# A change to a kernel

A Trainium2 kernel in raw Bass. Each change is traced through the code before it is run; then its result is given, and at the end why.

## The inputs

From the reference program:

~~~python
kernel_name = 'mk_adj_ffn_d4_adj_256_16a8cf'
~~~

The reference program's inputs, by name, type and shape:

~~~text
x: float32 [2708, 256]
adj: float32 [2708, 2708]
L0_gnn_W: float32 [256, 512]
L0_ffn_router_w: float32 [32, 256]
L0_ffn_router_b: float32 [32]
L0_ffn_W1: float32 [32, 256, 64]
L0_ffn_b1: float32 [32, 64]
L0_ffn_W2: float32 [32, 64, 256]
L0_ffn_b2: float32 [32, 256]
L1_gnn_W1: float32 [256, 256]
L1_gnn_b1: float32 [256]
L1_gnn_W2: float32 [256, 256]
L1_gnn_b2: float32 [256]
L1_gnn_W3: float32 [256, 256]
L1_gnn_b3: float32 [256]
L1_gnn_g1: float32 [256]
L1_gnn_be1: float32 [256]
L1_gnn_g2: float32 [256]
L1_gnn_be2: float32 [256]
L1_gnn_g3: float32 [256]
L1_gnn_be3: float32 [256]
L1_ffn_gate_w: float32 [256, 8]
L1_ffn_gate_b: float32 [8]
L1_ffn_W1: float32 [8, 256, 512]
L1_ffn_b1: float32 [8, 512]
L1_ffn_W2: float32 [8, 512, 256]
L1_ffn_b2: float32 [8, 256]
L2_gnn_W_proj: float32 [256, 256]
L2_gnn_b_proj: float32 [256]
L2_gnn_W_gcn: float32 [256, 256]
L2_gnn_b_gcn: float32 [256]
L2_ffn_Wg: float32 [256, 8]
L2_ffn_bg: float32 [8]
L2_ffn_bias: float32 [8]
L2_ffn_W1: float32 [8, 256, 512]
L2_ffn_b1: float32 [8, 512]
L2_ffn_W2: float32 [8, 512, 256]
L2_ffn_b2: float32 [8, 256]
L3_gnn_Wm: float32 [256, 256]
L3_gnn_al: float32 [64]
L3_gnn_ar: float32 [64]
L3_ffn_sW1: float32 [256, 256]
L3_ffn_sb1: float32 [256]
L3_ffn_sW2: float32 [256, 128]
L3_ffn_sb2: float32 [128]
L3_ffn_sW3: float32 [128, 256]
L3_ffn_sb3: float32 [256]
L3_ffn_eW1: float32 [4, 256, 128]
L3_ffn_eb1: float32 [4, 128]
L3_ffn_eW2: float32 [4, 128, 64]
L3_ffn_eb2: float32 [4, 64]
L3_ffn_eW3: float32 [4, 64, 256]
L3_ffn_eb3: float32 [4, 256]
L3_ffn_gW: float32 [256, 4]
L3_ffn_gb: float32 [4]
~~~

## The kernel

This version passes the check below. Parts that the changes do not touch are left out, as marked.

~~~python
from contextlib import ExitStack
import numpy as np
import concourse.bass as bass
from concourse import mybir
F32 = mybir.dt.float32
F16 = mybir.dt.float16
ALU = mybir.AluOpType
ACT = mybir.ActivationFunctionType
AX = mybir.AxisListType
N = 2708
D = 256
P = 128
KT = -(-N // P)
NP = KT * P
# ... lines 15 to 23 left out
HEADS, HF = 4, 64
THIRD = 2 * CW
# ... lines 26 to 29 left out
E0, H0 = 32, 64
E1, H1 = 8, 512
E3 = 4
GROUP = {E0: P, E1: 2 * P}
GROUPS = {E0: expert_groups(E0, 1, GROUP[E0]), E1: expert_groups(E1, 2, GROUP[E1])}
PER = {E0: 4, E1: 8}
WORDS = {E: -(-GROUPS[E] // PER[E]) for E in GROUPS}
TILES = {E: GROUPS[E] * GROUP[E] // P for E in GROUPS}
JMAX = max(TILES.values())
_COLS = {}
# ... lines 40 to 54 left out
WB = WL // 4
# ... lines 56 to 58 left out
ST = 512
SLOT = KT * P
HS = D + 2
def build(nc, io):
    ctx = ExitStack()
    with ctx:
# ... lines 65 to 70 left out
        XX = sb("XX", [P, KT * D])
        R2 = sb("R2", [P, KT * (HS + D) // 2])
        BIG = sb("BIG", [P, 7 * SLOT + 2048])
# ... lines 74 to 77 left out
        XH = XX[:, 0:NP].bitcast(F16).rearrange("p (f n) -> p f n", f=FT)
        XL = XX[:, NP:2 * NP].bitcast(F16).rearrange("p (f n) -> p f n", f=FT)
# ... lines 80 to 103 left out
        WH = sb("WH", [P, WL], F16)
# ... lines 105 to 116 left out
        iota = sb("iota", [1, JMAX])
# ... lines 118 to 123 left out
        lane16 = sb("lane16", [P, P], F16)
        tile16 = sb("tile16", [P, JMAX], F16)
# ... lines 126 to 128 left out
        padbig = sb("padbig", [P, 1])
# ... lines 130 to 136 left out
        eid = sb("eid", [1, JMAX], I32)
        degs = sb("degs", [P, KT])
        dinv = sb("dinv", [P, KT])
        dtmp = sb("dtmp", [P, 2, KT])
        sm = sb("sm", [P, 4, KT, 1])
# ... lines 142 to 158 left out
        last = nc.dram_tensor("last_split", (2, P, W3U), F16).ap()
# ... lines 160 to 164 left out
        LG = KT * E0
        rt = R2[:, 7 * LG:7 * LG + 4 * E0].rearrange("p (i e) -> p i e", i=4)
        rti = R2[:, 7 * LG + 4 * E0:7 * LG + 6 * E0].bitcast(I32).rearrange("p (i e) -> p i e", i=2)
        rt2 = R2[0:1, 7 * LG + 6 * E0:7 * LG + 6 * E0 + JMAX + 2].rearrange("p (j o) -> p j o", o=1)
        packed = R2[0:1, 7 * LG + 6 * E0 + JMAX + 2:7 * LG + 6 * E0 + 2 * JMAX + 2].rearrange("p (j o) -> p j o", o=1)
# ... lines 170 to 173 left out
        def work(at, n, dt=F32):
# ... lines 175 to 195 left out
        class Stage:
            def __init__(self, kind, **totals):
                self.kind, self.base = kind, {}
                for n, total in totals.items():
                    key = (kind, n)
                    if key not in sems:
                        sems[key], counts[key] = sem(f"{kind}_{n}"), 0
                    self.base[n] = counts[key]
                    counts[key] += total
                self.totals = totals
            def __getitem__(self, n):
                return sems[self.kind, n]
            def at(self, n):
                return self.base[n]
            def end(self, n):
                return self[n], self.base[n] + self.totals[n]
            def wait(self, eng, n, count):
                if count > 0:
                    eng.wait_ge(self[n], self.base[n] + count)
# ... lines 215 to 222 left out
        def after(eng, *stages):
            for st in stages:
                for s, v in st.done:
                    eng.wait_ge(s, v)
# ... lines 227 to 275 left out
        class Weights:
# ... lines 277 to 281 left out
            def at(self, b):
# ... lines 283 to 294 left out
            def pool(self, pool):
                for b in range(self.n):
                    m = self.base + b
                    pool.wait_ge(WS["hi"], m + 1)
                    pool.tensor_tensor(self.lo[:, self.at(b)], wstage[:, m % 4, 0:self.width], self.hi[:, self.at(b)],
                                       ALU.subtract).then_inc(WS["lo"], 1)
        def fsplit(n):
            return BIG[:, 0:n // 2].bitcast(F16), BIG[:, n // 2:n].bitcast(F16)
        class FromMemory:
            def __init__(self, i, hi, lo, n):
                self.i, self.parts, self.n, self.done = i, (hi, lo), n, []
            def sp(self, sp, sem):
                for c in range(4):
                    at = slice(c * self.n // 4, (c + 1) * self.n // 4)
# ... lines 309 to 312 left out
            def pool(self, pool):
                pass
        class LaterWeights:
            N = 4 * E1 * H1 // ST
            GROUPS = N // 2
# ... lines 318 to 326 left out
            def at(b):
# ... lines 328 to 330 left out
            def parts(self, b):
                return later[1, :, :, self.at(b)] if b < self.N else last[:, :, self.at(b - self.N)]
# ... lines 333 to 345 left out
            def high(self, act, s, g):
# ... lines 347 to 350 left out
            def low(self, pool):
# ... lines 352 to 356 left out
        NF = {0: 4 * E0 * H0, 1: 4 * E1 * H1, 2: 4 * E1 * H1}
        W = {0: Weights(io["w0"], WH, WLo, 4, WB)}
        F = {0: Weights(io["f0"], *fsplit(NF[0]), NF[0] // ST, ST)}
        W[1] = Weights(io["w1"], WH, WLo, 4, WB)
# ... lines 361 to 376 left out
        def newton(v, q, n, last=True):
# ... lines 378 to 495 left out
            def pool(self, pool):
                W[0].pool(pool)
            def dve(self, v, beside):
                s = self.st
                const_first(v)
                for i in range(PR + 5):
                    k = None
                    j = i - 5
                    if 0 <= j < PR:
                        b = 4 + 2 * (j % 2)
                        s.wait(v, "hh", j + 1)
                        v.tensor_tensor(x[:, pair(j), :], x[:, pair(j), :], ps[:, b:b + 2, 0:D], ALU.add).then_inc(s["xa"], 1)
                        v.tensor_tensor(HAl[:, pair(j), :], ps[:, b:b + 2, D:2 * D], HAh[:, pair(j), 0:D], ALU.subtract)\
                         .then_inc(s["hl"], 1)
                    if i < PR:
                        s.wait(v, "xe", i + 1)
                        for a in range(2):
                            k = stats(v, x[:, 2 * i + a, :], 2 * (i % 3) + a)
                    if 0 <= i - 3 < PR:
                        low_half(v, s, i - 3, (i - 3) % 2)
                    if i < PR:
                        aggregates(v, s, i, k)
                    if 0 <= i - 1 < PR:
                        scales(v, s, i - 1)
                    if i >= 8 and i < 16:
                        beside.early_low(v, (i - 8) // 2, i % 2)
# ... lines 522 to 529 left out
            def pool(self, pool):
                s = self.st
                after(pool, self.route, self.experts, W[1])
                for t in range(KT):
                    if t >= 4:
                        s.wait(pool, "ta", (t - 4) // 2 + 1)
                    pool.indirect_dma_start(yg1[:, t % 4, :], None, ys_dram[0:TILES[E0] * P, :],
                                            bass.IndirectOffsetOnAxis(ap=posu[:, 0, t:t + 1], axis=0)).then_inc(s[f"g{t % 4}"], 16)
# ... lines 538 to 630 left out
        class C1:
            GR = -(-PR // 2)
# ... lines 633 to 646 left out
            def pool(self, pool):
                s = self.st
                after(pool, *self.before)
                for i in range(PR):
                    s.wait(pool, "ag", i + 1)
                    root_pool(pool, 2 * (i % 3), 2, s)
# ... lines 653 to 846 left out
            def dve(self, v):
                s = self.st
                after(v, self.experts)
                for i in range(PR + 3):
                    if i < PR:
                        take_two(v, s, i)
                    j = i - 3
                    if 0 <= j < PR:
                        s.wait(v, "xh", j + 1)
                        v.tensor_tensor(self.columns(XL, j), self.tile(2 + j % 2), self.columns(XH, j), ALU.subtract)\
                         .then_inc(s["xl"], 1)
                    if i < PR:
                        s.wait(v, "ta", i + 1)
                        for a in range(2):
                            k = stats(v, x[:, 2 * i + a, :], 2 * (i % 3) + a)
                        aggregates(v, s, i, k)
                    if 0 <= i - 1 < PR:
                        scales(v, s, i - 1)
                s.wait(v, "xl", PR)
                for z in (XH, XL):
                    v.memset(z[:, :, N:NP], 0.0).then_inc(s["pz"], 1)
# ... lines 868 to 871 left out
        class Rows:
# ... lines 873 to 903 left out
            def high(self, act, s, t, turned):
# ... lines 905 to 912 left out
            def low(self, v, s, t):
# ... lines 914 to 939 left out
            def pool(self, pool):
                zero_tail(pool, self.st)
# ... lines 942 to 1037 left out
        class P1:
# ... lines 1039 to 1147 left out
            def act(self, act):
# ... lines 1149 to 1158 left out
                def high(m):
# ... lines 1160 to 1200 left out
            def pool(self, pool):
                LATER.low(pool)
            def dve(self, v):
# ... lines 1204 to 1234 left out
                for m in range(2 * KT):
# ... lines 1236 to 1244 left out
                    v.wait_ge(dv.sem, dv.inc(newton(v, q, 1, last=False)))
# ... lines 1246 to 1248 left out
                    v.tensor_tensor(row[:, m % 3, D:2 * D], nrow[:, t, :], row[:, m % 3, 0:D], ALU.subtract).then_inc(s["xl"], 1)
# ... lines 1250 to 1255 left out
                for t in range(KT + 1):
# ... lines 1257 to 1265 left out
                    if t < KT:
                        s.wait(v, "le", 2 * KT + 2 * t + 1)
                        v.wait_ge(dv.sem, dv.inc(newton(v, q, 1, last=False)))
# ... lines 1269 to 1277 left out
        class P2:
# ... lines 1279 to 1321 left out
            def pool(self, pool):
                s = self.st
                for t in range(KT + 1):
                    if t >= 1:
                        s.wait(pool, "ag", t)
                        root_pool(pool, (t - 1) % 4, 1, s)
                    if t == KT - 5:
                        zero_tail(pool, s)
# ... lines 1330 to 1358 left out
            def dve(self, v):
                s, rows = self.st, self.rows
                def split(t):
                    s.wait(v, "hi", t + 1)
                    v.tensor_tensor(pslot(t % 4)[:, 1], aslot(4 + t % 3), pslot(t % 4)[:, 0], ALU.subtract).then_inc(s["lo"], 1)
# ... lines 1364 to 1368 left out
                for t in range(KT + 2):
# ... lines 1370 to 1382 left out
                    if t >= 2:
                        rows.low(v, s, t - 2)
                    if t == 4:
                        rows.bias_out(v, s)
        class Route:
            def __init__(self, i, E, kind, prod):
# ... lines 1389 to 1400 stand in the diff
                for s, v in self.prod.freed:
                    sp.wait_ge(s, v)
                if self.i:
                    F[self.i].sp(sp, self.st["sel"])
# ... lines 1405 to 1408 left out
                else:
                    b2 = io["b2"][0:self.E, self.i * D:(self.i + 1) * D].rearrange("(o e) d -> o e d", o=1)
                    sp.dma_start(b2rows.rearrange("p (e d) -> p e d", d=D), b2.to_broadcast([P, self.E, D])).then_inc(self.st["sel"], 16)
                after(sp, self.prod)
                W[self.i + 1].sp(sp)
            def pool(self, pool):
                F[self.i].pool(pool)
            def pe(self, pe):
                s, E = self.st, self.E
                s.wait(pe, "mk", 1)
# ... lines 1419 to 1421 left out
                mm.then_inc(s["rk"], 1)
                for b in range(2):
                    pe.matmul(ps[:, 2 + b, 0:n], lt[:, :], m[:, b * n:(b + 1) * n], start=True, stop=False)
                    for t in range(KT - 1 if b else PR - 1):
                        a = max(t + 1, b * PR)
                        k = (b + 1) * PR - a
                        mm = pe.matmul(ps[:, 2 + b, n - k * E:n].rearrange("p (t e) -> p t e", e=E), one2[:, :],
# ... lines 1429 to 1439 stand in the diff
                return XX[:, 0:self.A * KT * P // 2].bitcast(F16).rearrange("p (q c) -> p q c", c=P)
            def T(self):
                return tval[:, 0:self.A * KT * 2 * self.J].rearrange("p (q j) -> p q j", j=2 * self.J)
            def T1(self):
                n = self.A * KT * self.J
                return XX[:, 2 * KT * P // 2:2 * KT * P // 2 + n // 2].bitcast(F16).rearrange("p (q j) -> p q j", j=self.J)
            def act(self, act):
# ... lines 1447 to 1449 left out
                ahead = {"argmax": 0, "softmax": 0, "top2": 16}[self.kind]
# ... lines 1451 to 1457 stand in the diff
                F[self.i].act(act, ahead)
                after(act, self.prod)
                W[self.i + 1].act(act)
            def dve(self, v):
                s, E, A, J = self.st, self.E, self.A, self.J
                shape = [P, KT, E]
                def link(op):
                    v.wait_ge(dv.sem, dv.inc(op))
                for z, n in self.prod.ready:
                    v.wait_ge(z, n)
                L, M, K1, F1, C, upto, K = (self.view(i) for i in (0, 1, 2, 4, 5, 3, 2))
                hk = PR
                for b in range(2):
                    op = v.tensor_tensor(L[:, b * hk:(b + 1) * hk, :], ps[:, 6 + b, 0:hk * E].rearrange("p (t e) -> p t e", e=E),
                                         gbias[:, 0:E].rearrange("p (o e) -> p o e", o=1).to_broadcast([P, hk, E]), ALU.add)
# ... lines 1473 to 1480 stand in the diff
                    link(v.tensor_tensor(onehot, K1, bc(sm[:, 2, :, :]), ALU.is_equal))
                m1, m2 = sm[:, 0, :, :], sm[:, 1, :, :]
                if self.kind == "argmax":
                    first_max(L, m1, C)
# ... lines 1485 to 1497 stand in the diff
                        ex = sm[:, 3, :, :]
                        link(v.tensor_tensor(ex, m2, m1, ALU.subtract))
                        v.sem_inc(s["a"], 1)
# ... lines 1501 to 1509 left out
                if A == 2:
                    v.tensor_tensor(m16, C, F1, ALU.add).then_inc(s["mk"], 1)
                else:
                    v.tensor_copy(m16, C).then_inc(s["mk"], 1)
# ... lines 1514 to 1521 left out
                s.wait(v, "rk", 1)
# ... lines 1523 to 1526 left out
                ends = scan(tiles, rt[:, 1, 0:E], rt[:, 2, 0:E], E, lambda z, i, j: z[:, i:j])
                first = rt[:, 3, 0:E]
                link(v.tensor_tensor(first, ends, tiles, ALU.subtract))
                s.wait(v, "rk", 2)
# ... lines 1531 to 1540 left out
                v.tensor_scalar(posl[:, 0:A, :], posu[:, 0:A, :], 7, None, ALU.logical_shift_right)
                link(v.tensor_scalar(posu[:, 0:A, :], posu[:, 0:A, :], P - 1, None, ALU.bitwise_and))
                high, low = (hl16[:, i, 0:A * KT] for i in range(2))
                v.tensor_copy(high, posl[:, 0:A, :].rearrange("p a t -> p (a t)"))
# ... lines 1545 to 1572 stand in the diff
                link(v.tensor_tensor(a, a, ps[:, 0, 0:J], ALU.add))
                if A == 1:
                    v.tensor_scalar(idxg[:, 0:J], a, 0.0, None, ALU.max).then_inc(s["ix"], 1)
                    v.tensor_scalar(posu[:, 0, :], posf[:, 0, :], float(J * P - 1), None, ALU.min).then_inc(s["cw"], 1)
                    return
# ... lines 1578 to 1583 stand in the diff
            def __init__(self, prod):
                self.st = Stage("deg", d=1, r=1, ok=1)
                self.done = [self.st.end("ok")]
            def pool(self, pool):
                self.st.wait(pool, "d", 1)
                pool.tensor_tensor(dinv[:, :], degs[:, :], mhalf[:, 0:1].to_broadcast([P, KT]), ALU.pow).then_inc(self.st["r"], 1)
            def dve(self, v):
                s = self.st
                v.scalar_tensor_tensor(degs[:, KT - 1:KT], padbig[:, :], 1.0 / 16384, degs[:, KT - 1:KT], ALU.mult, ALU.add)\
                 .then_inc(s["d"], 1)
                s.wait(v, "r", 1)
                v.wait_ge(dv.sem, dv.inc(v.tensor_tensor(dtmp[:, 0, :], degs[:, :], dinv[:, :], ALU.mult)))
                k = dv.inc(v.scalar_tensor_tensor(dtmp[:, 1, :], dtmp[:, 0, :], -0.5, dinv[:, :], ALU.mult, ALU.mult))
                v.wait_ge(dv.sem, k)
                v.scalar_tensor_tensor(dinv[:, :], dtmp[:, 1, :], 1.5, dinv[:, :], ALU.add, ALU.mult).then_inc(s["ok"], 1)
        class Many:
# ... lines 1600 to 1603 left out
            def pool(self, pool):
                self.st.wait(pool, "mx", 1)
                pool.partition_all_reduce(many_f[:, 1:2], many_f[:, 0:1], P, bass.bass_isa.ReduceOp.max).then_inc(self.st["ar"], 1)
            def dve(self, v):
                s = self.st
                for z, n in self.prod.counted:
                    v.wait_ge(z, n)
                v.tensor_reduce(many_f[:, 0:1], cnt[:, :], AX.X, ALU.max).then_inc(s["mx"], 1)
            def answer(self, v):
                s = self.st
                s.wait(v, "ar", 1)
                v.wait_ge(dv.sem, dv.inc(v.tensor_scalar(many_f[:, 2:3], many_f[:, 1:2], float(TOPK_ROWS), None, ALU.is_gt)))
                v.tensor_copy(many[:, :], many_f[0:1, 2:3]).then_inc(s["ok"], 1)
        def with_bias(v, s, e, out, both, done):
# ... lines 1618 to 1625 stand in the diff
                w = w // E ** i
            return w % E if i < PER[E] - 1 else w
        class Experts0:
            def __init__(self, hid, b1, func, route):
# ... lines 1630 to 1635 left out
            def sp(self, sp):
                s = self.st
# ... lines 1638 to 1643 stand in the diff
                    pool.wait_ge(z, n)
                after(pool, self.route.prod)
                def gather(j):
                    if j >= 4:
# ... lines 1648 to 1666 stand in the diff
                    s.wait(pe, "xf", j - 1)
                    for i in range(4):
# ... lines 1669 to 1682 left out
                def result(j):
# ... lines 1684 to 1689 left out
                    sel = selE[:, dyn(e[j], P)]
                    pe.matmul(ps[:, 4 + u, 0:D], sel, b2h[:, 0, :], start=False, stop=False)
# ... lines 1692 to 1697 stand in the diff
                for j in range(J):
                    if j + 3 < J:
# ... lines 1700 to 1709 stand in the diff
                    s.wait(act, "hm", j - 1)
                    act.activation(xf[:, u, :, :].rearrange("p i n -> p (i n)"), ps[:, u, 0:D].bitcast(F16), ACT.Copy)\
                       .then_inc(s["xf"], 1)
                def hidden(j):
# ... lines 1714 to 1719 left out
                    s.wait(act, "ha", j + 1)
                    s.wait(act, "ym", j - 1)
# ... lines 1722 to 1727 stand in the diff
                for j in range(J):
                    if j + 3 < J:
# ... lines 1730 to 1735 stand in the diff
                    u = j % 2
                    s.wait(v, "hi", j + 1)
                    v.tensor_tensor(hl[:, u, 0:1, :], hact[:, u, 0:1, :], hh[:, u, 0:1, :], ALU.subtract).then_inc(s["lo"], 1)
                for j in range(2):
                    low(j)
                for j in range(J):
                    if j + 2 < J:
                        low(j + 2)
                    s.wait(v, "ym", j + 1)
                    if j >= 4:
                        s.wait(v, f"w{j % 4}", 16 * (j // 4))
                    v.tensor_reduce(yo[:, j % 4, :], ps[:, 4 + j % 2, :].rearrange("p (h d) -> p d h", h=2), AX.X, ALU.add)\
                     .then_inc(s["yo"], 1)
        class Experts:
            HT = H1 // P
            def __init__(self, i, b1, func, route):
                self.i, self.J, self.Q = i, TILES[E1], GROUPS[E1]
                J, Q = self.J, self.Q
# ... lines 1754 to 1789 left out
            def pool(self, pool):
                s, Q = self.st, self.Q
                for z, n in self.route.indexed:
                    pool.wait_ge(z, n)
                after(pool, self.route.prod)
                def gather(q):
                    if q >= 3:
                        s.wait(pool, "t3", q - 2)
                    for a in range(2):
                        j = 2 * q + a
                        pool.indirect_dma_start(xg2[:, q % 3, a, :], None, xrows[:, :],
                                                bass.IndirectOffsetOnAxis(ap=idxg[:, j:j + 1], axis=0)).then_inc(s[f"g{q % 3}"], 16)
                for q in range(3):
                    gather(q)
                W[self.i + 1].pool(pool)
                after(pool, self.route)
                for q in (3, 4):
                    gather(q)
                for q in range(Q):
                    if q + 5 < Q:
                        gather(q + 5)
                    for j in (2 * q, 2 * q + 1):
# ... lines 1812 to 1824 stand in the diff
                    s.wait(pe, "xf", q - 1)
                    out = ps[:, u, :].bitcast(F16).rearrange("p (i a c) -> p i a c", i=4, a=2)
# ... lines 1827 to 1842 left out
                def result(q):
                    u = q % 2
                    s.wait(pe, "lo", q + 1)
                    for a in range(2):
                        s.wait(pe, "yo", 2 * q + a - 1)
                        rows = slice(a * P, (a + 1) * P)
                        for t in range(HT):
                            w = W2[:, :, dyn(at[q] * 2 + t * D, D)]
                            pe.matmul(ps[:, 6 + a, :].rearrange("p (h d) -> p h d", h=2), hh2[:, u, t, rows], w,
                                      start=t == 0, stop=False)
                            mm = pe.matmul(ps[:, 6 + a, 0:D], hl2[:, u, t, rows], w[:, 0], start=False, stop=t == HT - 1)
# ... lines 1854 to 1869 stand in the diff
                    s.wait(act, "hm", q - 1)
                    act.activation(xf2[:, u, :, :].rearrange("p i n -> p (i n)"), ps[:, u, :].bitcast(F16), ACT.Copy)\
                       .then_inc(s["xf"], 1)
                def hidden(q):
# ... lines 1874 to 1877 left out
                    for t in range(HT):
                        op = act.activation(hact2[:, u, t, :], ps[:, 2 + 2 * u + t // 2, t % 2 * 2 * P:(t % 2 + 1) * 2 * P],
                                            self.func, bias=cols[:, dyn(e * HT + (self.b1 + t), 1)])
                    op.then_inc(s["ha"], 1)
                    s.wait(act, "ha", q + 1)
                    s.wait(act, "ym", 2 * q - 2)
# ... lines 1884 to 1895 stand in the diff
                s, Q, e = self.st, self.Q, {}
                for z, n in self.route.done:
                    v.wait_ge(z, n)
                words = expert_words(v, E1)
                def low(q):
                    u = q % 2
                    s.wait(v, "hi", q + 1)
                    v.tensor_tensor(hl2[:, u, :, :], hact2[:, u, :, :], hh2[:, u, :, :], ALU.subtract).then_inc(s["lo"], 1)
# ... lines 1904 to 1919 left out
        class TopRows:
            BITS, STEP, REST = 31, 7, 6 + 24 + 3
# ... lines 1922 to 1925 left out
            A, F, S, E, O = (BIG[:, i * NP:(i + 1) * NP] for i in range(5))
            X, Y = X2[:, 0:NP], X2[:, NP:2 * NP]
# ... lines 1928 to 1930 left out
            def sp(self, sp):
                s = self.st
                with self.branch(sp):
                    with sp.Fori(0, KT) as t:
                        sp.dma_start(self.A, io["adj"][dyn(t * P, P), :]).then_inc(s["ld"], 16)
                        sp.wait_ge(s["cp"], t + 1)
                        sp.sem_inc(s["go"], 1)
# ... lines 1938 to 1940 left out
                        sp.sem_inc(s["go"], 1)
                sp.sem_inc(s["ok"], 1)
            def act(self, act):
                s = self.st
                with self.branch(act):
                    with act.Fori(0, KT) as t:
                        act.wait_ge(s["f"], t + 1)
                        act.activation(self.F, self.F, ACT.Tanh).then_inc(s["th"], 1)
# ... lines 1949 to 1957 left out
            def dve(self, v):
                s = self.st
                A, F, S, E, O = self.A, self.F, self.S, self.E, self.O
                cand, bit, trial, ge = (bits[:, i, :] for i in range(4))
                left, n = room[:, 0, :], room[:, 1, :]
                with self.branch(v), v.Fori(0, KT) as t:
                    at = t * (self.BITS * self.STEP + self.REST)
                    done = 0
                    def link(op, more=0):
                        nonlocal done
                        op.then_inc(s["v"], 1)
                        done += 1
                        v.wait_ge(s["v"], at + more + done)
                    v.wait_ge(s["ld"], 16 * t + 16)
                    v.scalar_tensor_tensor(F, A, 0.0, A, ALU.max, ALU.mult).then_inc(s["f"], 1)
# ... lines 1973 to 1975 left out
                    v.sem_inc(s["go"], 1)
                    with v.Fori(0, self.BITS) as b:
# ... lines 1978 to 1985 left out
                        v.sem_inc(s["go"], 1)
                    at = at + (self.BITS - 1) * self.STEP
# ... lines 1988 to 2001 left out
                    v.sem_inc(s["kp"], 1)
# ... lines 2003 to 2008 left out
        class GAT:
# ... lines 2010 to 2032 left out
            def first(h):
                return BIG[:, h * THIRD:(h + 1) * THIRD]
            def early_sp(self, sp, route):
                after(sp, route)
                sp.dma_start(R2[:, 0:512].rearrange("p (i d) -> p i d", i=2), io["al"]).then_inc(self.st["al"], 16)
            def scores(self, v):
                n = [0]
                def link(op):
                    n[0] += 1
                    op.then_inc(self.scored, 1)
                    v.wait_ge(self.scored, n[0])
# ... lines 2044 to 2077 left out
            A = BIG[:, 12 * THIRD:14 * THIRD].rearrange("p (u n) -> p u n", u=2)
            MK = BIG[:, 14 * THIRD:16 * THIRD].rearrange("p (u n) -> p u n", u=2)
            G = BIG[:, 16 * THIRD:16 * THIRD + 768].rearrange("p (u n) -> p u n", u=2)
# ... lines 2081 to 2185 left out
            def pool(self, pool):
                s = self.st
                pool.wait_ge(s["mx"], 1)
                pool.partition_all_reduce(gm[:, 1, :], gm[:, 0, :], P, bass.bass_isa.ReduceOp.max).then_inc(s["ar"], 1)
                def spread(x):
                    cols = slice(x * THIRD, (x + 1) * THIRD)
                    for i, tile in enumerate(self.Qb(x)):
                        q = q_dram[2 * i:2 * i + 2, cols].rearrange("(o h) n -> o h n", o=1)
                        pool.dma_start(tile, q.to_broadcast([P, 2, THIRD])).then_inc(s[f"q{x}"], 16)
                pool.wait_ge(s["qt"], 6)
                pool.dma_start(q_dram, self.QT[0:HEADS, :]).then_inc(s["qs"], 16)
                pool.wait_ge(s["qs"], 16)
                spread(1)
                pool.wait_ge(s["pp"], KT)
                spread(2)
                pool.wait_ge(s["used"], 3 * KT)
                for z in (cwh, cwl):
                    pool.memset(z, 0.0).then_inc(s["pad"], 1)
# ... lines 2204 to 2237 left out
            def dve(self, v):
                s = self.st
                links = [0]
                def link(op):
                    links[0] += 1
                    op.then_inc(s["v"], 1)
                    v.wait_ge(s["v"], links[0])
# ... lines 2245 to 2258 left out
                M = gm[:, 1, :].rearrange("p (o h) -> p o h", o=1).to_broadcast([P, KT, HEADS])
# ... lines 2260 to 2270 left out
                def body(n, k, u, turn, x):
# ... lines 2272 to 2277 left out
                    Q = self.Qb(x)
# ... lines 2279 to 2283 left out
                parts = {0: lambda z: self.take(v, z)}
# ... lines 2285 to 2291 left out
        class Tail:
            GT = CW // 4
            GR = 8
# ... lines 2295 to 2360 left out
            def pe(self, pe):
# ... lines 2362 to 2394 left out
                def first_layer(c):
                    X = [(XH[:, f, chunk(c)], XL[:, f, chunk(c)]) for f in range(FT)]
# ... lines 2397 to 2400 left out
                    for i in range(6):
# ... lines 2402 to 2405 left out
                        at = W3["sW1"] + i * P if i < 2 else W3["eW1"] + (i - 2) * P
# ... lines 2407 to 2453 left out
            def act(self, act):
# ... lines 2455 to 2467 left out
                def high(c):
# ... lines 2469 to 2538 left out
            def dve(self, v):
                n, g, s, gat, E, GT, GR = self.ln, self.gate, self.st, self.gat, self.E, self.GT, self.GR
                shape = [GT, GR, E]
                def link(op):
                    v.wait_ge(dv.sem, dv.inc(op))
# ... lines 2544 to 2551 left out
                def scale(c):
# ... lines 2553 to 2557 left out
                    v.scalar_tensor_tensor(self.sd_[:, u, :], self.r2_[:, u, :], 3.0, self.sd_[:, u, :],
                                           ALU.subtract, ALU.mult).then_inc(n["nt"], 1)
# ... lines 2560 to 2563 left out
                def low(c):
                    n.wait(v, "hi", c + 1)
                    v.tensor_tensor(XL[:, :, chunk(c)], self.d_[:, c % 2, :, :], XH[:, :, chunk(c)], ALU.subtract).then_inc(n["lo"], 1)
                def gates(x):
                    L, M, K1, F1, C = (self.small(i) for i in range(5))
                    m1, m2, top, ex = (sm[0:GT, i, 0:GR, :] for i in range(4))
                    def bc(z):
                        return z.to_broadcast(shape)
                    def first_max(src, best, onehot):
                        link(v.tensor_reduce(best, src, AX.X, ALU.max))
                        link(v.tensor_tensor(K1, src, bc(best), ALU.is_equal))
                        link(v.tensor_tensor(K1, K1, rev[0:GT, 0:E].rearrange("p (o e) -> p o e", o=1).to_broadcast(shape), ALU.mult))
                        link(v.tensor_reduce(top, K1, AX.X, ALU.max))
                        link(v.tensor_tensor(onehot, K1, bc(top), ALU.is_equal))
                    g.wait(v, "xv", x + 1)
                    g.wait(v, "tr", 2 * x)
                    v.tensor_copy(L, ps[0:GT, 4, 0:GR * E].rearrange("p (t e) -> p t e", e=E)).then_inc(g["cw"], 1)
                    g.wait(v, "cw", x + 1)
                    link(v.tensor_reduce(m1, L, AX.X, ALU.max))
                    v.tensor_tensor(M, L, bc(m1), ALU.subtract).then_inc(g["a"], 1)
# ... lines 2584 to 2590 left out
                    v.tensor_tensor(ex, m2, m1, ALU.subtract).then_inc(g["a"], 1)
# ... lines 2592 to 2597 left out
                    v.tensor_tensor(C, C, F1, ALU.add).then_inc(g["fm"], 1)
                def gate_low(x):
                    for c in (2 * x, 2 * x + 1):
                        g.wait(v, "rh", c + 1)
                        v.tensor_tensor(cwl[0:E, chunk(c)], ps[0:E, 5 - c % 2, 0:CW], cwh[0:E, chunk(c)], ALU.subtract).then_inc(g["rl"], 1)
# ... lines 2603 to 2615 left out
                for c in range(CH):
                    even, more = c % 2 == 0, c // 2 + 1 < CH // 2
                    for i in range(9):
                        src = self.a[:, i, :]
                        if i >= 7:
                            s.wait(v, "ha", c * 9 + i + 1)
                            s.wait(v, "bc", c + 1)
# ... lines 2623 to 2625 left out
                        v.tensor_tensor(self.lo[:, i, :], src, self.hi[:, i, :], ALU.subtract).then_inc(s["lo"], 1)
# ... lines 2627 to 2652 left out
        deg = Degrees(p0)
        e0 = Experts0(E0 * H0, _COLS["L0_b1"], ACT.Relu, r0)
# ... lines 2655 to 2659 left out
        top = TopRows("top", [e1, many_rows])
# ... lines 2661 to 2706 left out
        @block.vector
        def _(v):
# ... lines 2709 to 2716 stand in the diff
            r1.dve(v)
            many_rows.answer(v)
            e1.dve(v)
            top.dve(v)
# ... lines 2721 to 2769 left out
def layout(i):
# ... lines 2771 to 2786 left out
    for n, E, H in ((0, E0, H0), (1, E1, H1), (2, E1, H1)):
# ... lines 2788 to 2803 left out
    for e in range(E0):
        at = slice(e % 2 * H0, (e % 2 + 1) * H0)
# ... lines 2806 to 2827 left out
def kernel(**inputs):
# ... lines 2829 to 2832 left out
    io = {k[3:]: nc.dram_tensor(k, v.shape, mybir.dt.from_np(v.dtype), kind="ExternalInput").ap()
          for k, v in arrays.items()}
    io["out"] = nc.dram_tensor("out_xT", (P, FT, NC), F32, kind="ExternalOutput").ap()
# ... lines 2836 to 2839 left out
~~~

## The check

Each version is built for the chip and then run in the instruction-level simulator with its race detector on. The run must end, and the outputs must be finite and agree with the reference within bounds. A version can fail by a data race, a semaphore race, a deadlock, NaN or inf, wrong values, a read of memory that it has not written, or a refusal by the build. The simulator fills memory that was never written with NaN and refuses most reads of bytes that still belong to an earlier tile.

## Change 1, to the kernel above

~~~diff
--- before.py
+++ after.py
@@ -1389,12 +1389,17 @@
                 self.i, self.E, self.kind, self.prod = i, E, kind, prod
                 self.A = 1 if kind == "argmax" else 2
                 self.J, self.G, self.size = TILES[E], GROUPS[E], GROUP[E]
-                self.st = Stage("route", lm=1, v=0, a={"argmax": 0, "softmax": 2, "top2": 2}[kind], mk=1, rk=2, oh=1, ix=1,
+                self.st = Stage("route", lm=1, v=0, a={"argmax": 0, "softmax": 2, "top2": 2}[kind], mk=1, rk=2, oh=5, ix=1,
                                 cw=1, sel=16 if i == 0 else 16 * 9)
                 self.done = [self.st.end("cw"), self.st.end("sel")]
                 self.indexed = [self.st.end("ix")]
             def view(self, i):
                 return lg[i][:, 0:KT * self.E].rearrange("p (t e) -> p t e", e=self.E)
+            def parts(self):
+                n = self.A * KT
+                return [0, n * 6 // 22, n * 12 // 22, n * 18 // 22, n][0:4]
+            def exps(self):
+                return XX[:, 4200:4200 + KT * self.E].rearrange("p (t e) -> p t e", e=self.E)
             def mask16(self):
                 return lg[0][:, 0:KT * self.E // 2].bitcast(F16)
             def sp(self, sp):
@@ -1429,11 +1434,12 @@
                                        m[:, t * E:(t + 1) * E].rearrange("p (o e) -> p o e", o=1).to_broadcast([P, k, E]),
                                        start=False, stop=k == 1)
                 mm.then_inc(s["rk"], 1)
-                s.wait(pe, "oh", 1)
                 J = self.J
                 n = self.A * KT
                 R, T = self.R(), self.T()
                 for q in range(n):
+                    if q in self.parts():
+                        s.wait(pe, "oh", 2 + self.parts().index(q))
                     mm = pe.matmul(ps[:, 0, 0:2 * J], R[:, q, :], T[:, q, :], start=q == 0, stop=q == n - 1)
                 mm.then_inc(s["lm"], 1)
             def R(self):
@@ -1451,7 +1457,7 @@
                 F[self.i].act(act, 0, ahead)
                 if self.kind == "softmax":
                     s.wait(act, "a", 1)
-                    act.activation(self.view(1), self.view(1), ACT.Exp).then_inc(s["a"], 1)
+                    act.activation(self.exps(), self.exps(), ACT.Exp).then_inc(s["a"], 1)
                 if self.kind == "top2":
                     s.wait(act, "a", 1)
                     act.activation(sm[:, 3, :, :], sm[:, 3, :, :], ACT.Exp).then_inc(s["a"], 1)
@@ -1473,8 +1479,9 @@
                 link(op)
                 def bc(z):
                     return z.to_broadcast(shape)
-                def first_max(src, top, onehot):
-                    link(v.tensor_reduce(top, src, AX.X, ALU.max))
+                def first_max(src, top, onehot, found=False):
+                    if not found:
+                        link(v.tensor_reduce(top, src, AX.X, ALU.max))
                     link(v.tensor_tensor(K1, src, bc(top), ALU.is_equal))
                     link(v.tensor_tensor(K1, K1, rev[:, 0:E].rearrange("p (o e) -> p o e", o=1).to_broadcast(shape), ALU.mult))
                     link(v.tensor_reduce(sm[:, 2, :, :], K1, AX.X, ALU.max))
@@ -1485,13 +1492,8 @@
                 else:
                     if self.kind == "softmax":
                         link(v.tensor_reduce(m1, L, AX.X, ALU.max))
-                        link(v.tensor_tensor(M, L, bc(m1), ALU.subtract))
-                        v.sem_inc(s["a"], 1)
-                        s.wait(v, "a", 2)
-                        link(v.tensor_reduce(sm[:, 3, :, :], M, AX.X, ALU.add))
-                        link(v.reciprocal(sm[:, 3, :, :], sm[:, 3, :, :]))
-                        link(v.tensor_tensor(L, M, bc(sm[:, 3, :, :]), ALU.mult))
-                    first_max(L, m1, C)
+                        v.tensor_tensor(self.exps(), L, bc(m1), ALU.subtract).then_inc(s["a"], 1)
+                    first_max(L, m1, C, found=self.kind == "softmax")
                     link(v.scalar_tensor_tensor(M, C, -3.0e38, L, ALU.mult, ALU.add))
                     first_max(M, m2, F1)
                     if self.kind != "softmax":
@@ -1545,28 +1547,40 @@
                 link(v.tensor_copy(low, posu[:, 0:A, :].rearrange("p a t -> p (a t)")))
                 q = A * KT
                 R, T1, T2 = self.R(), self.T1(), self.T()
-                v.tensor_tensor(T1, tile16[:, 0:J].rearrange("p (o j) -> p o j", o=1).to_broadcast([P, q, J]),
-                                high.rearrange("p (q o) -> p q o", o=1).to_broadcast([P, q, J]), ALU.is_equal)
-                link(v.tensor_tensor(R, lane16[:, :].rearrange("p (o c) -> p o c", o=1).to_broadcast([P, q, P]),
-                                     low.rearrange("p (q o) -> p q o", o=1).to_broadcast([P, q, P]), ALU.is_equal))
+                link(v.tensor_tensor(T1, tile16[:, 0:J].rearrange("p (o j) -> p o j", o=1).to_broadcast([P, q, J]),
+                                     high.rearrange("p (q o) -> p q o", o=1).to_broadcast([P, q, J]), ALU.is_equal))
                 v.tensor_scalar(T2[:, :, 0:J], T1, pos1[:, 0:1], None, ALU.mult)
                 v.tensor_tensor(T2[:, :, J:2 * J], T1, which[:, 0:q].rearrange("p (q o) -> p q o", o=1).to_broadcast([P, q, J]),
                                 ALU.mult).then_inc(s["oh"], 1)
-                G = self.G
-                cmp = R2[0:1, 4 * LG:4 * LG + G * E].rearrange("p (j e) -> p j e", e=E)
-                link(v.tensor_tensor(cmp, iota[:, 0:G].rearrange("p (j o) -> p j o", o=1).to_broadcast([1, G, E]),
-                                     ends[0:1, :].rearrange("p (o e) -> p o e", o=1).to_broadcast([1, G, E]), ALU.is_ge))
-                link(v.tensor_reduce(rt2[:, 0:G, :], cmp, AX.X, ALU.add))
-                link(v.tensor_scalar(rt2[:, 0:G, :], rt2[:, 0:G, :], float(E - 1), None, ALU.min))
-                per, n = PER[E], WORDS[E]
-                if G < n * per:
-                    link(v.memset(rt2[:, G:n * per, :], 0.0))
-                digit = rt2[:, 0:n * per, :].rearrange("p (w i) o -> p w (i o)", i=per)
-                word = packed[:, 0:n, :]
-                for i in range(per - 2, -1, -1):
-                    out = word if i else eid[:, 0:n].rearrange("p (w o) -> p w o", o=1)
-                    link(v.scalar_tensor_tensor(out, digit[:, :, per - 1:per] if i == per - 2 else word, float(E),
-                                                digit[:, :, i:i + 1], ALU.mult, ALU.add))
+                for a, b in zip(self.parts(), self.parts()[1:] + [q]):
+                    v.tensor_tensor(R[:, a:b, :], lane16[:, :].rearrange("p (o c) -> p o c", o=1).to_broadcast([P, b - a, P]),
+                                    low[:, a:b].rearrange("p (q o) -> p q o", o=1).to_broadcast([P, b - a, P]), ALU.is_equal)\
+                     .then_inc(s["oh"], 1)
+                def last_numbers():
+                    if self.kind == "softmax":
+                        s.wait(v, "a", 2)
+                        link(v.tensor_reduce(sm[:, 2, :, :], self.exps(), AX.X, ALU.add))
+                        link(v.reciprocal(m1, sm[:, 2, :, :]))
+                        link(v.tensor_tensor(K, F1, self.exps(), ALU.mult))
+                        link(v.tensor_reduce(sm[:, 3, :, :], K, AX.X, ALU.add))
+                        link(v.tensor_tensor(m2, sm[:, 3, :, :], m1, ALU.mult))
+                    G = self.G
+                    cmp = R2[0:1, 4 * LG:4 * LG + G * E].rearrange("p (j e) -> p j e", e=E)
+                    link(v.tensor_tensor(cmp, iota[:, 0:G].rearrange("p (j o) -> p j o", o=1).to_broadcast([1, G, E]),
+                                         ends[0:1, :].rearrange("p (o e) -> p o e", o=1).to_broadcast([1, G, E]), ALU.is_ge))
+                    link(v.tensor_reduce(rt2[:, 0:G, :], cmp, AX.X, ALU.add))
+                    link(v.tensor_scalar(rt2[:, 0:G, :], rt2[:, 0:G, :], float(E - 1), None, ALU.min))
+                    per, n = PER[E], WORDS[E]
+                    if G < n * per:
+                        link(v.memset(rt2[:, G:n * per, :], 0.0))
+                    digit = rt2[:, 0:n * per, :].rearrange("p (w i) o -> p w (i o)", i=per)
+                    word = packed[:, 0:n, :]
+                    for i in range(per - 2, -1, -1):
+                        out = word if i else eid[:, 0:n].rearrange("p (w o) -> p w o", o=1)
+                        link(v.scalar_tensor_tensor(out, digit[:, :, per - 1:per] if i == per - 2 else word, float(E),
+                                                    digit[:, :, i:i + 1], ALU.mult, ALU.add))
+                if A == 1:
+                    last_numbers()
                 s.wait(v, "lm", 1)
                 a, b, c = (XX[:, 5440 + i * 64:5440 + i * 64 + J] for i in range(3))
                 link(v.tensor_scalar(a, ps[:, 0, J:2 * J], float(P), -1.0, ALU.mult, ALU.add))
@@ -1578,6 +1592,7 @@
                 link(v.tensor_scalar(b, a, float(NP), float(-NP), ALU.is_ge, ALU.mult))
                 link(v.tensor_tensor(b, b, a, ALU.add))
                 v.tensor_scalar(idxg[:, 0:J], b, 0.0, None, ALU.max).then_inc(s["ix"], 1)
+                last_numbers()
                 link(v.scalar_tensor_tensor(c, a, 0.0, dump[:, 0:J], ALU.is_lt, ALU.mult))
                 v.tensor_tensor(idxs[:, 0:J], a, c, ALU.add).then_inc(s["cw"], 1)
         class Degrees:
@@ -1618,8 +1633,9 @@
             k = dv.inc(v.tensor_tensor(out, both[:, 0:D], b2rows[:, dyn(e * D, D)], ALU.add))
             v.wait_ge(dv.sem, k)
             v.tensor_tensor(out, out, both[:, D:2 * D], ALU.add).then_inc(s[done], 1)
-        def expert_words(eng, E):
-            return [eng.value_load(eid[0:1, w:w + 1], min_val=0, max_val=E ** PER[E] - 1) for w in range(WORDS[E])]
+        def expert_words(eng, E, first=0, last=None):
+            return [eng.value_load(eid[0:1, w:w + 1], min_val=0, max_val=E ** PER[E] - 1)
+                    for w in range(first, WORDS[E] if last is None else last)]
         def expert_of(words, g, E):
             w, i = words[g // PER[E]], g % PER[E]
             if i:
@@ -1638,6 +1654,10 @@
                 for j in range(self.J):
                     s.wait(sp, "yo", j + 1)
                     sp.dma_start(ys_dram[j * P:(j + 1) * P, :], yo[:, j % 4, :]).then_inc(s[f"w{j % 4}"], 16)
+            SOON = 2
+            def next_words(self, eng, j):
+                w = self.SOON + j
+                return expert_words(eng, E0, w, w + 1) if w < WORDS[E0] else []
             def pool(self, pool, deg):
                 s = self.st
                 for z, n in self.route.indexed:
@@ -1648,19 +1668,20 @@
                         s.wait(pool, "t3", j - 3)
                     pool.indirect_dma_start(xg[:, j % 4, :], None, xrows[:, :],
                                             bass.IndirectOffsetOnAxis(ap=idxg[:, j:j + 1], axis=0)).then_inc(s[f"g{j % 4}"], 16)
-                for j in range(4):
+                for j in range(self.J):
                     gather(j)
-                deg.pool(pool)
-                W[1].pool(pool)
-                for j in range(4, self.J):
-                    gather(j)
+                    if j == 16:
+                        deg.pool(pool)
+                    if j == 32:
+                        W[1].pool(pool)
             def pe(self, pe):
-                after(pe, self.route, F[0])
+                for z, n in self.route.indexed:
+                    pe.wait_ge(z, n)
                 s = self.st
                 W1h = self.wh[:, 0:2 * self.hid].rearrange("p (f h) -> p f h", f=FT)
                 W1l = self.wl[:, 0:2 * self.hid].rearrange("p (f h) -> p f h", f=FT)
                 W2 = BIG[:, 0:4 * self.hid].bitcast(F16).rearrange("p (h x) -> p h x", h=2)[:, :, 2 * self.hid:]
-                J, e, at, words = self.J, {}, {}, expert_words(pe, E0)
+                J, e, at = self.J, {}, {}
                 def turn(j):
                     u = j % 2
                     s.wait(pe, f"g{j % 4}", 16 * (j // 4) + 16)
@@ -1692,6 +1713,8 @@
                     pe.matmul(ps[:, 4 + u, 0:D], sel, b2l[:, 0, :], start=False, stop=True).then_inc(s["ym"], 1)
                 turn(0)
                 turn(1)
+                after(pe, self.route, F[0])
+                words = expert_words(pe, E0, 0, self.SOON)
                 hidden(0)
                 turn(2)
                 hidden(1)
@@ -1700,10 +1723,11 @@
                         turn(j + 3)
                     if j + 2 < J:
                         hidden(j + 2)
+                    words += self.next_words(pe, j)
                     result(j)
             def act(self, act):
                 after(act, self.route)
-                s, J, words = self.st, self.J, expert_words(act, E0)
+                s, J = self.st, self.J
                 def turned(j):
                     u = j % 2
                     s.wait(act, "t3", j + 1)
@@ -1722,6 +1746,7 @@
                     act.activation(hh[:, u, 0:1, :], hact[:, u, 0:1, :], ACT.Copy).then_inc(s["hi"], 1)
                 turned(0)
                 turned(1)
+                words = expert_words(act, E0, 0, self.SOON)
                 hidden(0)
                 turned(2)
                 hidden(1)
@@ -1730,6 +1755,7 @@
                         turned(j + 3)
                     if j + 2 < J:
                         hidden(j + 2)
+                    words += self.next_words(act, j)
             def dve(self, v):
                 s, J = self.st, self.J
                 def low(j):
@@ -1812,13 +1838,16 @@
                         s.wait(pool, "yo", j + 1)
                         pool.indirect_dma_start(ys_dram[:, :], bass.IndirectOffsetOnAxis(ap=idxs[:, j:j + 1], axis=0),
                                                 yo2[:, j % 4, :], None).then_inc(s[f"sc{j % 4}"], 16)
+            def next_words(self, eng, q):
+                return expert_words(eng, E1, q + 1, q + 2) if q + 1 < WORDS[E1] else []
             def pe(self, pe):
-                after(pe, self.route, F[self.i])
+                for z, n in self.route.indexed:
+                    pe.wait_ge(z, n)
                 s, HT, Q, hid = self.st, self.HT, self.Q, E1 * H1
                 W1h = self.wh[:, 0:2 * hid].rearrange("p (f h) -> p f h", f=FT)
                 W1l = self.wl[:, 0:2 * hid].rearrange("p (f h) -> p f h", f=FT)
                 W2 = BIG[:, 0:4 * hid].bitcast(F16).rearrange("p (h x) -> p h x", h=2)[:, :, 2 * hid:]
-                at, words = {}, expert_words(pe, E1)
+                at = {}
                 def turn(q):
                     u = q % 2
                     s.wait(pe, f"g{q % 3}", 32 * (q // 3) + 32)
@@ -1854,16 +1883,20 @@
                         mm.then_inc(s["ym"], 1)
                 turn(0)
                 turn(1)
+                after(pe, self.route, F[self.i])
+                words = expert_words(pe, E1, 0, 1)
                 hidden(0)
                 for q in range(Q):
                     if q + 2 < Q:
                         turn(q + 2)
                     if q + 1 < Q:
                         hidden(q + 1)
+                    words += self.next_words(pe, q)
                     result(q)
             def act(self, act):
-                after(act, self.route)
-                s, HT, Q, words = self.st, self.HT, self.Q, expert_words(act, E1)
+                for z, n in self.route.indexed:
+                    act.wait_ge(z, n)
+                s, HT, Q = self.st, self.HT, self.Q
                 def turned(q):
                     u = q % 2
                     s.wait(act, "t3", q + 1)
@@ -1884,12 +1917,15 @@
                     act.activation(hh2[:, u, :, :], hact2[:, u, :, :], ACT.Copy).then_inc(s["hi"], 1)
                 turned(0)
                 turned(1)
+                after(act, self.route)
+                words = expert_words(act, E1, 0, 1)
                 hidden(0)
                 for q in range(Q):
                     if q + 2 < Q:
                         turned(q + 2)
                     if q + 1 < Q:
                         hidden(q + 1)
+                    words += self.next_words(act, q)
                     for b in self.next_weights(q):
                         self.weights_high(act, b)
             def dve(self, v, between=None):
@@ -2709,8 +2745,8 @@
             s0.dve(v, p0)
             p0.dve(v)
             r0.dve(v)
+            e0.dve(v)
             deg.dve(v)
-            e0.dve(v)
             c0.dve(v)
             p1.dve(v)
             many_rows.dve(v)
~~~

### Trace

1. The hunks, in order.
 - Route init: `oh` total 1 to 5. New `parts()` gives four start indices. New `exps()` is `XX[:, 4200:4200+KT*E]`.
 - Route pe: the single `oh` wait becomes one wait per part, before matmuls into `ps[:, 0]`.
 - Route act: Exp for "softmax" runs on `exps()` instead of `view(1)`.
 - Route dve: `first_max` gains `found`. The softmax normalisation is deferred. `R` is written in four pieces. `last_numbers()` (weights and `eid`) runs before `lm` for A=1, after `ix` for A=2.
 - `expert_words` gains `first` and `last`.
 - Experts0: `SOON`, `next_words`. The pool loop is merged, with `deg.pool` at j==16 and `W[1].pool` at j==32. pe waits for `indexed`, then for the route after two turns. act loads its words later.
 - Experts: the same for pe and act, words one at a time.
 - Vector block: `e0.dve(v)` moves ahead of `deg.dve(v)`.

2. Counts of `oh`. For A=1, n=22 and the parts are 0, 6, 12, 18. For A=2, n=44 and they are 0, 12, 24, 36. The DVE increments once after `T2` and once per `R` piece: 1+4=5, equal to `oh=5`. The PE waits for 2, 3, 4, 5 at q=0, 6, 12, 18. At value 2, `T2` and piece 0 are done. `T1` is now under `link`, which waits for it before `T2` reads it. This closes on `s.wait(pe, "oh", 2 + self.parts().index(q))`.

3. Does `exps()` overlap `R`, `T1` or a, b, c in `XX`? `XX` has 22*256=5632 columns. With A=2, `R` is 0:2816. For E1 a tight bound on tiles of 256 rows over 5416 assignments and 8 experts is 21+8=29 groups, so J=58. `T1` takes 22*58=1276 columns, up to 4092. `exps()` for E=8 is 4200:4376, and a, b, c start at 5440. They are disjoint under that bound; `expert_groups` itself is left out. Whether another engine still reads `XX` after `prod.ready` rests on left-out lines.

4. Semaphore `a` for "softmax". The DVE increments on the subtraction (1), ACT waits for 1 and increments on Exp (2), and `last_numbers` has `s.wait(v, "a", 2)`. The total stays 2. `first_max` may skip its reduce because `m1` was just reduced under `link`.

5. Values of the deferred weights. The top weight is exp(0)/sum = 1/sum, written to `m1` by `reciprocal`. The second is the sum of `F1*exps` times `m1`, written to `m2`. These are the former probabilities. In `last_numbers` `F1` is read before `cmp` writes `R2` at `4*LG`. Whether the position code overwrites `F1` is in left-out lines 1531 to 1540.

6. Early turns by the PE. Turn writes `ps[:, u]`, banks 0 and 1. The route's last PSUM reads there are the `a` computation from `ps[:, 0, J:2*J]` and `ps[:, 0, 0:J]`, both linked before `.then_inc(s["ix"], 1)`. The PE waits for `indexed`, so bank 0 is free. For A=2, `last_numbers` runs after `ix` beside the gathers and ACT's `turned`. Whether `xg2` or `xf2` shares bytes with `R2` depends on `work`, which is left out.

7. Words. Experts0 loads words 0 and 1 after `after(pe, self.route, F[0])`, then word 2+j before `result(j)`. `hidden(j+2)` at trip j needs word (j+2)//4. Trip 6 reaches hidden(8), word 2, loaded at trip 0. In Experts, word 0 comes first and q+1 at trip q; hidden(8) at q=7 needs word 1, loaded at trip 0. `eid` is complete before `cw`, which `route` waits for.

8. Pool order in Experts0 against the DVE order. The pool now runs
 `for j in range(self.J): gather(j)`, then `if j == 16: deg.pool(pool)`.
 `deg.pool` begins with `self.st.wait(pool, "d", 1)`. The increment of `d` is the first instruction of `Degrees.dve`: `.then_inc(s["d"], 1)`. Only one `Degrees` object is printed (`deg = Degrees(p0)`), and nothing else printed increments that semaphore. The vector block now reads `r0.dve(v)`, `e0.dve(v)`, `deg.dve(v)`. Can `e0.dve` finish with only the gathers issued so far?

9. How large is J? 2708 rows in tiles of 128 need at least 22 tiles, and padding over 32 experts only adds to that; the change itself has a branch at j==32. So J exceeds 17 whatever `expert_groups` returns.

10. The run by hand.
 - Pool: gather(0) to gather(3) go at once; gather(4) waits for `t3` at 1, and so on. gather(16) waits for `t3` 13, which the pipeline reaches with earlier tiles. Then the pool stops on `d` >= 1.
 - PE: turn(16) needs `g0` >= 16*4+16=80; gathers 0, 4, 8, 12, 16 give 80. turn(17) needs `g1` >= 16*(17//4)+16=80; gathers 1, 5, 9, 13 give 64. gather(17) lies behind the pool's wait, so the PE stops.
 - ACT: turned(17) waits for `t3` >= 18, so it stops and `hi` never reaches 18.
 - DVE: `low(17)`, issued at j=15 through `low(j + 2)`, has `s.wait(v, "hi", j + 1)` = 18, and stops inside `e0.dve`.
 - `deg.dve` follows on the same queue, so `d` stays 0.
 The DVE is one in-order queue; the Trainium skill describes it so, and a later instruction there cannot pass the blocked wait.

11. Could another path release it? `Stage.wait` emits the wait whenever count > 0, and here count is 1. The printed `Experts0.dve` holds no call of `deg`. Before the change, `deg.dve` stood ahead of `e0.dve`, so `d` came before the first `low`. The cycle is therefore pool (`d`), DVE (`hi` 18), ACT (`t3` 18), PE (`g1` 80), pool.

12. Weighing. The cycle in step 10 is certain on every schedule. The possible overlaps in steps 3 and 6 rest on unprinted addresses, and the counts and values checked elsewhere close. The forecast is a hang in layer 0's experts at tile 17.

Verdict before the run: it deadlocks (chance of passing: 3 in 100).

### Result

The version deadlocked.

~~~text
DeadlockException: Deadlock detected!
simulate(): machine quiescent with 7 timeline(s) still parked — deadlock:
  Core 0: PE waits for PL, PL waits for DVE, DVE waits for ACT, ACT waits for PE.
  The program has branches, so an instruction said to be still to come may never run.
  Core 0: PE is stuck at I-20411 (EventSemaphore, just before kernel.py:1690): seq_g1 (Sem164) is 64 and must be >= 80. PL I-15814 (DMACopy, kernel.py:1669) would add 16, but comes 2 instructions after I-15810, where PL is stuck; 54 more instructions would add to it.
  Core 0: PL is stuck at I-15810 (TensorTensor, kernel.py:1604): deg_d (Sem160) is 0 and must be >= 1. DVE I-9689 (TensorScalarPtr, kernel.py:1607) would add 1, but comes 112 instructions after I-9504, where DVE is stuck.
  Core 0: DVE is stuck at I-9504 (TensorTensor, kernel.py:1764): seq_hi (Sem138) is 38 and must be >= 39. ACT I-2321 (Activation, kernel.py:1746) would add 1, but comes 6 instructions after I-2302, where ACT is stuck; 121 more instructions would add to it.
  Core 0: ACT is stuck at I-2302 (EventSemaphore, just before kernel.py:1735): seq_t3 (Sem167) is 17 and must be >= 18. PE I-20415 (Matmult, kernel.py:1690) would add 1, but comes 4 instructions after I-20411, where PE is stuck; 92 more instructions would add to it.
  Core 0: SP is stuck at I-220 (DMACopy, kernel.py:1656): seq_yo (Sem172) is 14 and must be >= 15. DVE I-9507 (TensorReduce, kernel.py:1773) would add 1, but comes 2 instructions after I-9504, where DVE is stuck; 153 more instructions would add to it.
~~~

## Trying a fix

Step 10 found it: `seq_g1` 64 of 80 stops PE, `seq_t3` 17 of 18 ACT, `seq_hi` 38 of 39 DVE (base likely 21), `deg_d` 0 of 1 Pool. With all of `deg.dve` behind `e0.dve`, Pool must issue every gather before `deg.pool`; restoring only DVE's order would block it at `r`.

~~~diff
--- before.py
+++ after.py
@@ -1671,8 +1671,7 @@
                 for j in range(self.J):
                     gather(j)
-                    if j == 16:
-                        deg.pool(pool)
                     if j == 32:
                         W[1].pool(pool)
+                deg.pool(pool)
             def pe(self, pe):
                 for z, n in self.route.indexed:
~~~

All gathers now precede Pool's wait for `d`, so `e0.dve` can finish and reach `deg.dve`, whose wait for `r` then finds Pool ready. No count changes. `W[1].pool` stays at tile 32 and needs only earlier ACT work, likely done. The main risk is a second fault that the deadlock hid: layer 1's early turns and `exps()` rest on addresses in left-out lines. Chance of passing: 80 in 100.

The patched version passed the check.

The pass confirms that the cycle is gone, and layer 1's early turns and `exps()` showed no fault in the simulator; the patched version was not run on a chip. The patch cures the fault but gives up the `j == 16` place among the gathers for `deg.pool`. "base likely 21" is a guess from step 10's count and false: DVE stands in `low(16)`, so the base is 22.

## Why change 1 failed

The deciding rule, from the code and the message, is that a wait must not stand, on its own in-order queue, ahead of work that is needed to reach its increment. Before the change `deg.dve(v)` preceded `e0.dve(v)`, and `deg.pool` followed only four gathers. A chip would hang too: the Trainium skill's PSUM page calls the VectorE queue strict FIFO, and its hang guide names unsatisfiable semaphore waits.

The trace in hindsight. Steps 8 to 10 decided it and found the real cycle. Step 10 is false in "`low(17)`, issued at j=15 through `low(j + 2)`, has `s.wait(v, "hi", j + 1)` = 18, and stops inside `e0.dve`". ACT stops in turned(17) before hidden(16), and PE stops before result(14), so DVE halts at trip 14 in low(16), needing the 17th `hi` of this stage. The reported 39 fits that with base 22, and `yo` at 14 agrees. Step 11 repeats the error in "DVE (`hi` 18)"; the count is 17.

Steps 3, 5 and 6 left overlaps open on left-out lines. The deadlock settles none of them; the patched version keeps those lines and met no such fault in the simulator.

To carry over. When a helper with halves on two engines is moved on either queue, check that the half that signals comes before any work that needs what stands behind the waiting half. Run the pipeline to the exact trip where each engine stops.
